# Deeper look-ahead for the row transposes: four row slots sharing the transpose bank, split fields narrowed to 28–31, six product buffers

A Trainium2 kernel in raw Bass, reviewed for correctness before it was run.

## The reference

~~~python
import numpy as np
import jax
import jax.numpy as jnp
def _softmax(x, axis=-1):
    return jax.nn.softmax(x, axis=axis)
def _gelu(x):
    return jax.nn.gelu(x, approximate=True)
def _silu(x):
    return jax.nn.silu(x)
def _sigmoid(x):
    return jax.nn.sigmoid(x)
def _layernorm(x, axis=-1, eps=1e-05):
    m = jnp.mean(x, axis=axis, keepdims=True)
    v = jnp.var(x, axis=axis, keepdims=True)
    return (x - m) / jnp.sqrt(v + eps)
def _scatter_add(tgt, idx, src, axis=0):
    return tgt.at[idx].add(src)
def _segment_sum(src, seg, n):
    return jax.ops.segment_sum(src, seg, n)
kernel_name = 'mk_dlrm_tower_d1_rec_r8_60fe41'
def setup_inputs(seed: int=0):
    np.random.seed(seed)
    _w = jnp.asarray
    def _rec_inputs():
        import jax
        import jax.numpy as jnp
        _tk = jax.random.key(seed)
        dense_ctx = jax.random.normal(jax.random.fold_in(_tk, 190), (512, 16), jnp.float32)
        ids = jnp.stack([jax.random.randint(jax.random.fold_in(_tk, 200 + f), (512,), 0, v, jnp.int32) for f, v in enumerate([12500, 12500, 12500, 125000, 1000, 12500, 1250, 1000, 1250, 1250, 12500, 1000, 1250, 125000, 125000, 1000, 1000, 12500, 12500, 1000, 12500, 1000, 1250, 1000, 1250, 1250, 1250, 1000, 1000, 1250, 1000, 1000])], axis=1)
        tbl_0 = 0.05 * jax.random.normal(jax.random.fold_in(_tk, 500 + 0), (12500, 64), jnp.float32)
        tbl_1 = 0.05 * jax.random.normal(jax.random.fold_in(_tk, 500 + 1), (12500, 64), jnp.float32)
        tbl_2 = 0.05 * jax.random.normal(jax.random.fold_in(_tk, 500 + 2), (12500, 64), jnp.float32)
        tbl_3 = 0.05 * jax.random.normal(jax.random.fold_in(_tk, 500 + 3), (125000, 64), jnp.float32)
        tbl_4 = 0.05 * jax.random.normal(jax.random.fold_in(_tk, 500 + 4), (1000, 64), jnp.float32)
        tbl_5 = 0.05 * jax.random.normal(jax.random.fold_in(_tk, 500 + 5), (12500, 64), jnp.float32)
        tbl_6 = 0.05 * jax.random.normal(jax.random.fold_in(_tk, 500 + 6), (1250, 64), jnp.float32)
        tbl_7 = 0.05 * jax.random.normal(jax.random.fold_in(_tk, 500 + 7), (1000, 64), jnp.float32)
        tbl_8 = 0.05 * jax.random.normal(jax.random.fold_in(_tk, 500 + 8), (1250, 64), jnp.float32)
        tbl_9 = 0.05 * jax.random.normal(jax.random.fold_in(_tk, 500 + 9), (1250, 64), jnp.float32)
        tbl_10 = 0.05 * jax.random.normal(jax.random.fold_in(_tk, 500 + 10), (12500, 64), jnp.float32)
        tbl_11 = 0.05 * jax.random.normal(jax.random.fold_in(_tk, 500 + 11), (1000, 64), jnp.float32)
        tbl_12 = 0.05 * jax.random.normal(jax.random.fold_in(_tk, 500 + 12), (1250, 64), jnp.float32)
        tbl_13 = 0.05 * jax.random.normal(jax.random.fold_in(_tk, 500 + 13), (125000, 64), jnp.float32)
        tbl_14 = 0.05 * jax.random.normal(jax.random.fold_in(_tk, 500 + 14), (125000, 64), jnp.float32)
        tbl_15 = 0.05 * jax.random.normal(jax.random.fold_in(_tk, 500 + 15), (1000, 64), jnp.float32)
        tbl_16 = 0.05 * jax.random.normal(jax.random.fold_in(_tk, 500 + 16), (1000, 64), jnp.float32)
        tbl_17 = 0.05 * jax.random.normal(jax.random.fold_in(_tk, 500 + 17), (12500, 64), jnp.float32)
        tbl_18 = 0.05 * jax.random.normal(jax.random.fold_in(_tk, 500 + 18), (12500, 64), jnp.float32)
        tbl_19 = 0.05 * jax.random.normal(jax.random.fold_in(_tk, 500 + 19), (1000, 64), jnp.float32)
        tbl_20 = 0.05 * jax.random.normal(jax.random.fold_in(_tk, 500 + 20), (12500, 64), jnp.float32)
        tbl_21 = 0.05 * jax.random.normal(jax.random.fold_in(_tk, 500 + 21), (1000, 64), jnp.float32)
        tbl_22 = 0.05 * jax.random.normal(jax.random.fold_in(_tk, 500 + 22), (1250, 64), jnp.float32)
        tbl_23 = 0.05 * jax.random.normal(jax.random.fold_in(_tk, 500 + 23), (1000, 64), jnp.float32)
        tbl_24 = 0.05 * jax.random.normal(jax.random.fold_in(_tk, 500 + 24), (1250, 64), jnp.float32)
        tbl_25 = 0.05 * jax.random.normal(jax.random.fold_in(_tk, 500 + 25), (1250, 64), jnp.float32)
        tbl_26 = 0.05 * jax.random.normal(jax.random.fold_in(_tk, 500 + 26), (1250, 64), jnp.float32)
        tbl_27 = 0.05 * jax.random.normal(jax.random.fold_in(_tk, 500 + 27), (1000, 64), jnp.float32)
        tbl_28 = 0.05 * jax.random.normal(jax.random.fold_in(_tk, 500 + 28), (1000, 64), jnp.float32)
        tbl_29 = 0.05 * jax.random.normal(jax.random.fold_in(_tk, 500 + 29), (1250, 64), jnp.float32)
        tbl_30 = 0.05 * jax.random.normal(jax.random.fold_in(_tk, 500 + 30), (1000, 64), jnp.float32)
        tbl_31 = 0.05 * jax.random.normal(jax.random.fold_in(_tk, 500 + 31), (1000, 64), jnp.float32)
        _rk = jax.random.fold_in(_tk, 7)
        W_top1 = 0.0606339 * jax.random.normal(jax.random.fold_in(_tk, 801), (272, 512), jnp.float32)
        W_top2 = 0.0441942 * jax.random.normal(jax.random.fold_in(_tk, 802), (512, 256), jnp.float32)
        W_top3 = 0.0625 * jax.random.normal(jax.random.fold_in(_tk, 803), (256, 1), jnp.float32)
        b_top1 = jnp.zeros((512,), jnp.float32)
        b_top2 = jnp.zeros((256,), jnp.float32)
        return (dense_ctx, ids, tbl_0, tbl_1, tbl_2, tbl_3, tbl_4, tbl_5, tbl_6, tbl_7, tbl_8, tbl_9, tbl_10, tbl_11, tbl_12, tbl_13, tbl_14, tbl_15, tbl_16, tbl_17, tbl_18, tbl_19, tbl_20, tbl_21, tbl_22, tbl_23, tbl_24, tbl_25, tbl_26, tbl_27, tbl_28, tbl_29, tbl_30, tbl_31, W_top1, b_top1, W_top2, b_top2, W_top3)
    dense_ctx, ids, tbl_0, tbl_1, tbl_2, tbl_3, tbl_4, tbl_5, tbl_6, tbl_7, tbl_8, tbl_9, tbl_10, tbl_11, tbl_12, tbl_13, tbl_14, tbl_15, tbl_16, tbl_17, tbl_18, tbl_19, tbl_20, tbl_21, tbl_22, tbl_23, tbl_24, tbl_25, tbl_26, tbl_27, tbl_28, tbl_29, tbl_30, tbl_31, W_top1, b_top1, W_top2, b_top2, W_top3 = _rec_inputs()
    def _L0_rec_setup():
        import jax, jax.numpy as jnp
        import numpy as np
        EMB_DIM = 64
        NUM_FIELDS = 32
        NUM_PAIRS = NUM_FIELDS * (NUM_FIELDS - 1) // 2
        D1 = 256
        BATCH = 256
        key = jax.random.key(seed)
        k1, k2, k3 = jax.random.split(key, 3)
        feat_emb = jax.random.normal(k1, (BATCH, NUM_FIELDS, EMB_DIM), dtype=jnp.float32)
        lim_k = float(np.sqrt(6.0 / (EMB_DIM + EMB_DIM)))
        kernel = jax.random.uniform(k2, (EMB_DIM, NUM_PAIRS, EMB_DIM), minval=-lim_k, maxval=lim_k, dtype=jnp.float32)
        lim_w = float(np.sqrt(6.0 / (NUM_PAIRS + D1)))
        W = jax.random.uniform(k3, (D1, NUM_PAIRS), minval=-lim_w, maxval=lim_w, dtype=jnp.float32)
        b = jnp.zeros((D1,), dtype=jnp.float32)
        return {'feat_emb': feat_emb, 'kernel': kernel, 'W': W, 'b': b}
    _L0_rec_all = _L0_rec_setup()
    _L0_rec_in = {k: v for k, v in _L0_rec_all.items() if k in ('kernel', 'W', 'b')}
    del _L0_rec_all
    return {'dense_ctx': dense_ctx, 'ids': ids, 'tbl_0': tbl_0, 'tbl_1': tbl_1, 'tbl_2': tbl_2, 'tbl_3': tbl_3, 'tbl_4': tbl_4, 'tbl_5': tbl_5, 'tbl_6': tbl_6, 'tbl_7': tbl_7, 'tbl_8': tbl_8, 'tbl_9': tbl_9, 'tbl_10': tbl_10, 'tbl_11': tbl_11, 'tbl_12': tbl_12, 'tbl_13': tbl_13, 'tbl_14': tbl_14, 'tbl_15': tbl_15, 'tbl_16': tbl_16, 'tbl_17': tbl_17, 'tbl_18': tbl_18, 'tbl_19': tbl_19, 'tbl_20': tbl_20, 'tbl_21': tbl_21, 'tbl_22': tbl_22, 'tbl_23': tbl_23, 'tbl_24': tbl_24, 'tbl_25': tbl_25, 'tbl_26': tbl_26, 'tbl_27': tbl_27, 'tbl_28': tbl_28, 'tbl_29': tbl_29, 'tbl_30': tbl_30, 'tbl_31': tbl_31, 'W_top1': W_top1, 'b_top1': b_top1, 'W_top2': W_top2, 'b_top2': b_top2, 'W_top3': W_top3, 'L0_rec_kernel': _L0_rec_in['kernel'], 'L0_rec_W': _L0_rec_in['W'], 'L0_rec_b': _L0_rec_in['b']}
def reference(dense_ctx, ids, tbl_0, tbl_1, tbl_2, tbl_3, tbl_4, tbl_5, tbl_6, tbl_7, tbl_8, tbl_9, tbl_10, tbl_11, tbl_12, tbl_13, tbl_14, tbl_15, tbl_16, tbl_17, tbl_18, tbl_19, tbl_20, tbl_21, tbl_22, tbl_23, tbl_24, tbl_25, tbl_26, tbl_27, tbl_28, tbl_29, tbl_30, tbl_31, W_top1, b_top1, W_top2, b_top2, W_top3, L0_rec_kernel, L0_rec_W, L0_rec_b):
    import jax
    import jax.numpy as jnp
    def _L0_rec_ref(feat_emb, kernel, W, b):
        import jax, jax.numpy as jnp
        import numpy as np
        EMB_DIM = 64
        NUM_FIELDS = 32
        NUM_PAIRS = NUM_FIELDS * (NUM_FIELDS - 1) // 2
        D1 = 256
        BATCH = 256
        num_fields = feat_emb.shape[1]
        rows, cols = np.triu_indices(num_fields, k=1)
        p = feat_emb[:, rows, :]
        q = feat_emb[:, cols, :]
        pij = jnp.einsum('bpe,dpe,bpd->bp', p, kernel, q)
        return pij @ W.T + b
    e = jnp.stack([tbl_0[ids[:, 0]], tbl_1[ids[:, 1]], tbl_2[ids[:, 2]], tbl_3[ids[:, 3]], tbl_4[ids[:, 4]], tbl_5[ids[:, 5]], tbl_6[ids[:, 6]], tbl_7[ids[:, 7]], tbl_8[ids[:, 8]], tbl_9[ids[:, 9]], tbl_10[ids[:, 10]], tbl_11[ids[:, 11]], tbl_12[ids[:, 12]], tbl_13[ids[:, 13]], tbl_14[ids[:, 14]], tbl_15[ids[:, 15]], tbl_16[ids[:, 16]], tbl_17[ids[:, 17]], tbl_18[ids[:, 18]], tbl_19[ids[:, 19]], tbl_20[ids[:, 20]], tbl_21[ids[:, 21]], tbl_22[ids[:, 22]], tbl_23[ids[:, 23]], tbl_24[ids[:, 24]], tbl_25[ids[:, 25]], tbl_26[ids[:, 26]], tbl_27[ids[:, 27]], tbl_28[ids[:, 28]], tbl_29[ids[:, 29]], tbl_30[ids[:, 30]], tbl_31[ids[:, 31]]], axis=1)
    z = _L0_rec_ref(e, L0_rec_kernel, L0_rec_W, L0_rec_b)
    z = z.reshape(z.shape[0], -1)
    h = jnp.concatenate([z, dense_ctx], axis=1)
    h = jnp.maximum(h @ W_top1 + b_top1, 0.0)
    h = jnp.maximum(h @ W_top2 + b_top2, 0.0)
    y = h @ W_top3
    return y
_drawn_inputs = setup_inputs
def setup_inputs(seed=0):
    import zlib
    import numpy as np
    out = dict(_drawn_inputs(seed))
    spreads = {'b_top1': (0.0, 0.1), 'b_top2': (0.0, 0.1), 'L0_rec_b': (0.0, 0.1)}
    factors = {'tbl_0': 3.303,
     'tbl_1': 3.068,
     'tbl_2': 3.264,
     'tbl_3': 3.445,
     'tbl_4': 3.634,
     'tbl_5': 3.196,
     'tbl_6': 3.033,
     'tbl_7': 3.08,
     'tbl_8': 3.29,
     'tbl_9': 2.954,
     'tbl_10': 3.424,
     'tbl_11': 3.242,
     'tbl_12': 3.258,
     'tbl_13': 3.309,
     'tbl_14': 3.125,
     'tbl_15': 3.443,
     'tbl_16': 3.553,
     'tbl_17': 3.222,
     'tbl_18': 3.258,
     'tbl_19': 2.949,
     'tbl_20': 3.085,
     'tbl_21': 3.588,
     'tbl_22': 3.633,
     'tbl_23': 3.117,
     'tbl_24': 3.357,
     'tbl_25': 3.181,
     'tbl_26': 3.339,
     'tbl_27': 3.3,
     'tbl_28': 3.416,
     'tbl_29': 3.548,
     'tbl_30': 3.248,
     'tbl_31': 3.337}
    for name, (base, spread) in spreads.items():
        noise = np.random.default_rng([zlib.crc32(name.encode()), seed]).standard_normal(out[name].shape)
        drawn = base * np.exp(spread * noise) if base else spread * noise
        out[name] = jnp.asarray(drawn.astype(out[name].dtype))
    for name, factor in factors.items():
        out[name] = (out[name] * factor).astype(out[name].dtype)
    return out
~~~

## The kernel before

This version passed the check below.

~~~python
from contextlib import ExitStack
import concourse.bass as bass
from concourse import mybir
FIELDS, DIM = 32, 64
PAIRS = FIELDS * (FIELDS - 1) // 2
PAIR_SPLIT = 4
PBLOCK = PAIRS // PAIR_SPLIT
BATCH, ROWS = 512, 128
TILES = BATCH // ROWS
STEPS = TILES // 2
D1, CTX, H1, H2 = 256, 16, 512, 256
SPLIT_FROM = 26
PREPS = FIELDS // 2
WHOLE_PREPS = SPLIT_FROM // 2
ACT_SHARE = 0.42
POOL_UNITS = ()
GATHERS = 4
GATHER_AT = (0, 1, 2, 3, 4, 5, 6, 7)
POOL_LEVELS = (32, 16, 8)
POOL_LAG = 5
KCHUNK = 32 * DIM
ROWS_LAG = 1
RAW_BUFFERS = 3
def first_column(j):
    return (j // 2) * (j // 2 - 1) * DIM if j % 2 == 0 else (j // 2) ** 2 * DIM
def first_split_column(j):
    return (j * (j - 1) - SPLIT_FROM * (SPLIT_FROM - 1)) // 2 * DIM
KCOLS = first_column(SPLIT_FROM + 1)
KCHUNKS = -(-KCOLS // KCHUNK)
SPLIT_COLS = first_split_column(FIELDS)
def cut_units():
    units = []
    for j in range(1, FIELDS):
        parts = 1 if j <= 16 else 2 if j < FIELDS - 2 else 3
        edges = [j * c // parts for c in range(parts + 1)]
        units += [(j, a, b - a) for a, b in zip(edges, edges[1:])]
    return units
UNITS_OF = cut_units()
UNITS = len(UNITS_OF)
SEED = 2 * UNITS
T_BUFFERS = 3
PRODUCT_BUFFERS = 8
assert UNITS % T_BUFFERS == 0 and UNITS % PRODUCT_BUFFERS == 0
TAIL_STAGES = 5
TAIL_AFTER = (14, 20, 26, 32, 38)
def act_pairs(u):
    return 0 if u in POOL_UNITS else max(1, round(UNITS_OF[u][2] * ACT_SHARE))
def sums_behind(u):
    own = [u - 1] if u > 1 and u - 1 not in POOL_UNITS else []
    pooled = [u - POOL_LAG] if u - POOL_LAG in POOL_UNITS else []
    return own + pooled + ([u] if u == UNITS - 1 else [])
DVE_ORDER = [v for u in range(UNITS) for v in sums_behind(u)]
ACT_ORDER = [u for u in range(UNITS) if u not in POOL_UNITS]
assert sorted(DVE_ORDER) == list(range(1, UNITS)) and POOL_LAG < PRODUCT_BUFFERS
def summed(order, u):
    if u < 0:
        return summed(order, u + UNITS) - len(order)
    while u >= 0 and u not in order:
        u -= 1
    return order.index(u) + 1 if u >= 0 else 0
def prep_begun_by(u):
    prep = UNITS_OF[u][0] // 2
    return prep if u == 0 or UNITS_OF[u - 1][0] // 2 != prep else None
def last_unit(prep):
    return max(u for u, (j, *_) in enumerate(UNITS_OF) if j // 2 <= prep)
def slot_free(prep):
    whole = prep < WHOLE_PREPS
    same = [p for p in (range(WHOLE_PREPS) if whole else range(WHOLE_PREPS, PREPS)) if p % 2 == prep % 2]
    before = same.index(prep) - 1
    return last_unit(same[before]) + 1 - (UNITS if before < 0 else 0)
def doublings(tiles, prep):
    same = [p for p in range(WHOLE_PREPS, PREPS) if p % 2 == prep % 2]
    return tiles * len(same) + same.index(prep) + 1
SPLIT_BEFORE = {6 + 2 * (j - SPLIT_FROM): j for j in range(SPLIT_FROM, FIELDS)}
def build(nc, tables, ids, k_cols, k_twice, w_pairs, b_pairs, ctx_t, w1, b1, w2, b2, w3, y):
    f32, f32r, i32 = mybir.dt.float32, mybir.dt.float32r, mybir.dt.int32
    ALU, ACT, AX = mybir.AluOpType, mybir.ActivationFunctionType, mybir.AxisListType
    ctx = ExitStack()
    with ctx:
        def sb(name, shape, dt=f32):
            return ctx.enter_context(nc.sbuf_tensor(name, shape, dt))
        def sem(name):
            return ctx.enter_context(nc.semaphore(name))
        k_sb = sb("k_sb", [128, KCOLS])
        ids_sb = sb("ids_sb", [ROWS, TILES + 1, FIELDS], i32)
        rows_id = [sb(f"rows_id{h}", [ROWS, FIELDS], i32) for h in range(2)]
        emb = [sb(f"emb{h}", [ROWS, FIELDS * DIM]) for h in range(2)]
        emb_parts = [[sb(f"emb_parts{s}{p}", [128, 2, ROWS], f32r) for p in range(2)] for s in range(2)]
        k_raw = [sb(f"k_raw{r}", [128, (FIELDS - 1) * DIM]) for r in range(RAW_BUFFERS)]
        k_split = sb("k_split", [128, SPLIT_COLS], f32r)
        emb_t = [[sb(f"emb_t{s}{p}", [128, ROWS]) for p in range(2)] for s in range(2)]
        product = [sb(f"product{g}", [ROWS, 16, DIM]) for g in range(PRODUCT_BUFFERS)]
        pij = [sb(f"pij{h}", [ROWS, PAIRS]) for h in range(2)]
        pij_t = sb("pij_t", [PBLOCK, PAIR_SPLIT, ROWS])
        z_t = sb("z_t", [128, D1 // 128, ROWS])
        h1_t = sb("h1_t", [128, H1 // 128, ROWS])
        h2_t = sb("h2_t", [128, H2 // 128, ROWS])
        y_row = sb("y_row", [1, ROWS + BATCH])
        ident = sb("ident", [128, 128])
        w_pairs_sb = sb("w_pairs_sb", [PBLOCK, PAIR_SPLIT, D1])
        b_pairs_sb = sb("b_pairs_sb", [128, D1 // 128])
        ctx_sb = sb("ctx_sb", [CTX, ROWS + BATCH])
        w1z_sb = sb("w1z_sb", [128, D1 // 128, H1])
        w1c_sb = sb("w1c_sb", [CTX, H1])
        b1_sb = sb("b1_sb", [128, H1 // 128])
        w2_sb = sb("w2_sb", [128, H1 // 128, H2])
        b2_sb = sb("b2_sb", [128, H2 // 128])
        w3_sb = sb("w3_sb", [128, H2 // 128])
        t_ps = [ctx.enter_context(nc.psum_tensor(f"t_ps{p}", [ROWS, 16, DIM], f32))
                for p in range(T_BUFFERS)]
        emb_ps = ctx.enter_context(nc.psum_tensor("emb_ps", [128, 512], f32))
        tail_ps = ctx.enter_context(nc.psum_tensor("tail_ps", [128, 512], f32))
        ids_loaded = sem("ids_loaded")
        ids_copied = sem("ids_copied")
        gathered = [[sem(f"gathered{h}_{m}") for m in range(FIELDS // 2)] for h in range(2)]
        k_loaded = [sem(f"k_loaded{c}") for c in range(KCHUNKS)]
        raw_loaded = [sem(f"raw_loaded{r}") for r in range(RAW_BUFFERS)]
        k_hi_ready = sem("k_hi_ready")
        k_split_ready = sem("k_split_ready")
        emb_hi_ready = sem("emb_hi_ready")
        pool_added = sem("pool_added")
        weights_loaded = sem("weights_loaded")
        zeroed = sem("zeroed")
        ident_ready = sem("ident_ready")
        emb_in_psum = sem("emb_in_psum")
        emb_copied = sem("emb_copied")
        rows_doubled = [sem(f"rows_doubled{s}") for s in range(2)]
        t_ready = sem("t_ready")
        product_ready = sem("product_ready")
        act_summed = sem("act_summed")
        dve_summed = sem("dve_summed")
        tail_mm = sem("tail_mm")
        tail_out = sem("tail_out")
        y_stored = sem("y_stored")
        gathers_begun = sem("gathers_begun")
        WEIGHTS = [(w_pairs_sb[:, :, :], w_pairs), (b_pairs_sb[:, :], b_pairs),
                   (w1z_sb[:, :, :], w1[0:D1, :].rearrange("(c p) o -> p c o", p=128)),
                   (ctx_sb[:, :], ctx_t), (w1c_sb[:, :], w1[D1:D1 + CTX, :]), (b1_sb[:, :], b1),
                   (w2_sb[:, :, :], w2.rearrange("(c p) o -> p c o", p=128)),
                   (b2_sb[:, :], b2), (w3_sb[:, :], w3)]
        block = ctx.enter_context(nc.Block())
        @block.sync
        def _(sp):
            sp.dma_start(ids_sb[:, 0:TILES, :], ids.rearrange("(t b) f -> b t f", b=ROWS)).then_inc(ids_loaded, 16)
            for c in range(KCHUNKS):
                if c >= 1:
                    sp.wait_ge(gathered[0][c - 1], 32)
                cols = slice(c * KCHUNK, min((c + 1) * KCHUNK, KCOLS))
                sp.dma_start(k_sb[:, cols], k_cols[:, cols]).then_inc(k_loaded[c], 16)
            sp.wait_ge(gathered[0][FIELDS // 2 - 4], 32)
            for to, of in WEIGHTS:
                sp.dma_start(to, of).then_inc(weights_loaded, 16)
            with sp.Fori(0, STEPS) as step:
                for h in range(2):
                    for prep in range(WHOLE_PREPS, PREPS):
                        slot = prep % 2
                        sp.wait_ge(emb_copied, SEED + (step * 2 + h) * PREPS + prep + 1)
                        for p in range(2):
                            own, other = slice(p * DIM, (p + 1) * DIM), slice((1 - p) * DIM, (2 - p) * DIM)
                            parts = emb_parts[slot][p]
                            sp.dma_start(parts[other, :, :].bitcast(f32), parts[own, :, :].bitcast(f32))\
                              .then_inc(rows_doubled[slot], 16)
            sp.wait_ge(tail_out, SEED + (TILES + 1) * TAIL_STAGES)
            sp.dma_start(y, y_row[:, ROWS:ROWS + BATCH]).then_inc(y_stored, 16)
            sp.wait_ge(y_stored, 16)
        @block.gpsimd
        def _(pool):
            pool.memset(ident[:, :], 0.0).then_inc(ident_ready, 1)
            pool.wait_ge(ident_ready, 1)
            pool.affine_select(out=ident[:, :], in_=ident[:, :], compare_op=ALU.not_equal, fill=1.0,
                               base=0, pattern=[[-1, 128]], channel_multiplier=1).then_inc(ident_ready, 1)
            pool.wait_ge(ids_loaded, 16)
            def begin_gathers(step, h):
                pool.wait_ge(product_ready, SEED + (step * 2 + h - 1) * UNITS)
                pool.tensor_copy(rows_id[h][:, :], ids_sb[:, bass.ds(step * 2 + h, 1), :]
                                 if not isinstance(step, int) else ids_sb[:, step * 2 + h, :])\
                    .then_inc(ids_copied, 1)
                pool.wait_ge(ids_copied, step * 2 + h + 1)
                pool.sem_inc(gathers_begun, 1)
            def gather(h, fields):
                for f in fields:
                    pool.indirect_dma_start(
                        emb[h][:, f * DIM:(f + 1) * DIM], None, tables[f],
                        bass.IndirectOffsetOnAxis(rows_id[h][:, f:f + 1], 0),
                    ).then_inc(gathered[h][f // 2], 16)
            def add_products(step, h, u):
                tile, n = step * 2 + h, UNITS_OF[u][2]
                pool.wait_ge(product_ready, SEED + tile * UNITS + u + 1)
                for c, left in enumerate(POOL_LEVELS):
                    begun = (tile * len(POOL_UNITS) + POOL_UNITS.index(u)) * len(POOL_LEVELS) + c
                    terms = product[u % PRODUCT_BUFFERS]
                    if c > 0:
                        pool.wait_ge(pool_added, begun)
                    pool.tensor_tensor(terms[:, 0:n, 0:left], terms[:, 0:n, 0:left],
                                       terms[:, 0:n, left:2 * left], ALU.add).then_inc(pool_added, 1)
            begin_gathers(0, 0)
            gather(0, range(FIELDS))
            with pool.Fori(0, STEPS) as step:
                for h in range(2):
                    if h == 0:
                        begin_gathers(step, 1)
                    else:
                        with pool.If(step < STEPS - 1):
                            begin_gathers(step + 1, 0)
                    for u in range(UNITS):
                        if u in GATHER_AT:
                            c = GATHER_AT.index(u) * GATHERS
                            if h == 0:
                                gather(1, range(c, c + GATHERS))
                            else:
                                with pool.If(step < STEPS - 1):
                                    gather(0, range(c, c + GATHERS))
                        if u in POOL_UNITS:
                            add_products(step, h, u)
        @block.tensor
        def _(pe):
            pe.wait_ge(ident_ready, 2)
            pe.wait_ge(zeroed, 5)
            def transpose_rows(step, h, prep):
                pe.wait_ge(emb_copied, SEED + (step * 2 + h) * PREPS + prep)
                pe.wait_ge(gathered[h][prep], (step + 1) * 32)
                rows = emb[h][:, 2 * prep * DIM:(2 * prep + 2) * DIM]
                pe.transpose(emb_ps[:, 0:ROWS], rows, ident[:, :]).then_inc(emb_in_psum, 1)
            def tail(tile, before, stage):
                pe.wait_ge(tail_out, SEED + tile * TAIL_STAGES + stage)
                if stage == 0:
                    pe.wait_ge(dve_summed, SEED + tile * len(DVE_ORDER))
                    pe.wait_ge(act_summed, SEED + tile * len(ACT_ORDER))
                    for c in range(PAIR_SPLIT):
                        done = pe.transpose(tail_ps[0:PBLOCK, c * ROWS:(c + 1) * ROWS],
                                            pij[before][:, c * PBLOCK:(c + 1) * PBLOCK], ident[:, :])
                if stage == 1:
                    pe.wait_ge(weights_loaded, 16 * len(WEIGHTS))
                    for o in range(D1 // 128):
                        for c in range(PAIR_SPLIT):
                            done = pe.matmul(tail_ps[:, o * ROWS:(o + 1) * ROWS],
                                             w_pairs_sb[:, c, o * 128:(o + 1) * 128], pij_t[:, c, :],
                                             start=c == 0, stop=c == PAIR_SPLIT - 1)
                if stage == 2:
                    for o in range(H1 // 128):
                        for c in range(D1 // 128):
                            pe.matmul(tail_ps[:, o * ROWS:(o + 1) * ROWS],
                                      w1z_sb[:, c, o * 128:(o + 1) * 128], z_t[:, c, :],
                                      start=c == 0, stop=False)
                        done = pe.matmul(tail_ps[:, o * ROWS:(o + 1) * ROWS],
                                         w1c_sb[:, o * 128:(o + 1) * 128],
                                         ctx_sb[:, bass.ds(tile * ROWS, ROWS)],
                                         start=False, stop=True)
                if stage == 3:
                    for o in range(H2 // 128):
                        for c in range(H1 // 128):
                            done = pe.matmul(tail_ps[:, o * ROWS:(o + 1) * ROWS],
                                             w2_sb[:, c, o * 128:(o + 1) * 128], h1_t[:, c, :],
                                             start=c == 0, stop=c == H1 // 128 - 1)
                if stage == 4:
                    for c in range(H2 // 128):
                        done = pe.matmul(tail_ps[0:1, 0:ROWS], w3_sb[:, c:c + 1], h2_t[:, c, :],
                                         start=c == 0, stop=c == H2 // 128 - 1)
                done.then_inc(tail_mm, 1)
            with pe.Fori(0, STEPS) as step:
                for h in range(2):
                    transpose_rows(step, h, 0)
                    for u, (j, i0, n) in enumerate(UNITS_OF):
                        prep = prep_begun_by(u)
                        if prep is not None:
                            if prep + 1 < PREPS:
                                transpose_rows(step, h, prep + 1)
                            if prep < WHOLE_PREPS:
                                pe.wait_ge(emb_copied, SEED + (step * 2 + h) * PREPS + prep + 1)
                            else:
                                pe.wait_ge(rows_doubled[prep % 2], doublings(step * 2 + h, prep) * 32)
                        pe.wait_ge(product_ready, SEED + (step * 2 + h) * UNITS + u + 1 - T_BUFFERS)
                        banks = [(a, min(8, n - a)) for a in range(0, n, 8)]
                        if j < SPLIT_FROM:
                            at = first_column(j) + i0 * DIM
                            for c in range(at // KCHUNK, (at + n * DIM - 1) // KCHUNK + 1):
                                pe.wait_ge(k_loaded[c], 16)
                            for a, w in banks:
                                done = pe.matmul(t_ps[u % T_BUFFERS][:, a:a + w, :],
                                                 emb_t[j // 2 % 2][j % 2][:, :],
                                                 k_sb[:, at + a * DIM:at + (a + w) * DIM],
                                                 start=True, stop=True)
                        else:
                            at = first_split_column(j) + i0 * DIM
                            pe.wait_ge(k_split_ready, j - SPLIT_FROM + 1)
                            for part in range(2):
                                for a, w in banks:
                                    done = pe.matmul(t_ps[u % T_BUFFERS][:, a:a + w, :],
                                                     emb_parts[j // 2 % 2][j % 2][:, part, :],
                                                     k_split[:, at + a * DIM:at + (a + w) * DIM],
                                                     start=part == 0, stop=part == 1)
                        done.then_inc(t_ready, 1)
                        if u in TAIL_AFTER:
                            tail(step * 2 + h, 1 - h, TAIL_AFTER.index(u))
            for stage in range(TAIL_STAGES):
                tail(TILES, 1, stage)
        @block.vector
        def _(dve):
            for s in range(2):
                for p in range(2):
                    dve.memset(emb_t[s][p][(1 - p) * DIM:(2 - p) * DIM, :], 0.0).then_inc(zeroed, 1)
            dve.memset(pij[1][:, :], 0.0).then_inc(zeroed, 1)
            def sum_products(step, h, u):
                j, i0, n = UNITS_OF[u]
                tile, n = step * 2 + h, n - act_pairs(u)
                terms = product[u % PRODUCT_BUFFERS][:, 0:n, :]
                if u in POOL_UNITS:
                    done = (tile * len(POOL_UNITS) + POOL_UNITS.index(u) + 1) * len(POOL_LEVELS)
                    dve.wait_ge(pool_added, done)
                    terms = product[u % PRODUCT_BUFFERS][:, 0:n, 0:POOL_LEVELS[-1]]
                dve.wait_ge(product_ready, SEED + tile * UNITS + u + 1)
                q = j * (j - 1) // 2 + i0
                dve.tensor_reduce(pij[h][:, q:q + n], terms, AX.X, ALU.add).then_inc(dve_summed, 1)
            def split_kernel(j):
                c, at = j - SPLIT_FROM, first_split_column(j)
                dve.wait_ge(k_hi_ready, c + 1)
                low = k_split[DIM:2 * DIM, at:at + j * DIM]
                dve.tensor_tensor(low, k_raw[c % RAW_BUFFERS][DIM:2 * DIM, 0:j * DIM],
                                  low.bitcast(f32), ALU.subtract).then_inc(k_split_ready, 1)
            def split_rows(step, h, prep):
                dve.wait_ge(emb_hi_ready, (step * 2 + h) * (PREPS - WHOLE_PREPS) + prep - WHOLE_PREPS + 1)
                for p in range(2):
                    parts, own = emb_parts[prep % 2][p], slice(p * DIM, (p + 1) * DIM)
                    done = dve.tensor_tensor(parts[own, 1, :], emb_ps[own, 0:ROWS],
                                             parts[own, 0, :].bitcast(f32), ALU.subtract)
                done.then_inc(emb_copied, 1)
            with dve.Fori(0, STEPS) as step:
                for h in range(2):
                    dve.wait_ge(tail_mm, SEED + (step * 2 + h - 1) * TAIL_STAGES + 1)
                    for u, (j, i0, n) in enumerate(UNITS_OF):
                        if h == 0 and i0 == 0 and j - 1 in SPLIT_BEFORE:
                            with dve.If(step < 1):
                                split_kernel(SPLIT_BEFORE[j - 1])
                        tile, before = step * 2 + h, u - PRODUCT_BUFFERS
                        dve.wait_ge(t_ready, SEED + tile * UNITS + u + 1)
                        dve.wait_ge(act_summed, SEED + tile * len(ACT_ORDER) + summed(ACT_ORDER, before))
                        dve.wait_ge(dve_summed, SEED + tile * len(DVE_ORDER) + summed(DVE_ORDER, before))
                        dve.tensor_tensor(
                            product[u % PRODUCT_BUFFERS][:, 0:n, :], t_ps[u % T_BUFFERS][:, 0:n, :],
                            emb[h][:, i0 * DIM:(i0 + n) * DIM].rearrange("p (i e) -> p i e", e=DIM),
                            ALU.mult).then_inc(product_ready, 1)
                        prep = prep_begun_by(u - ROWS_LAG) if u >= ROWS_LAG else None
                        if prep is not None and WHOLE_PREPS <= prep + 1 < PREPS:
                            split_rows(step, h, prep + 1)
                        for v in sums_behind(u):
                            sum_products(step, h, v)
        @block.scalar
        def _(act):
            for s in (product_ready, act_summed, dve_summed, t_ready, emb_copied, tail_mm, tail_out):
                act.nop().then_inc(s, SEED)
            def copy_rows(step, h, prep):
                tile = step * 2 + h
                act.wait_ge(emb_in_psum, tile * PREPS + prep + 1)
                act.wait_ge(t_ready, SEED + tile * UNITS + slot_free(prep))
                for p in range(2):
                    own = slice(p * DIM, (p + 1) * DIM)
                    to = emb_t[prep % 2][p][own, :] if prep < WHOLE_PREPS else emb_parts[prep % 2][p][own, 0, :]
                    done = act.copy(to, emb_ps[own, 0:ROWS])
                done.then_inc(emb_copied if prep < WHOLE_PREPS else emb_hi_ready, 1)
            def load_raw(c):
                at, cols = first_split_column(SPLIT_FROM + c), (SPLIT_FROM + c) * DIM
                act.dma_start(k_raw[c % RAW_BUFFERS][:, 0:cols], k_twice[:, at:at + cols])\
                   .then_inc(raw_loaded[c % RAW_BUFFERS], 16)
            def split_kernel(j):
                c, at = j - SPLIT_FROM, first_split_column(j)
                act.wait_ge(raw_loaded[c % RAW_BUFFERS], 16 * (c // RAW_BUFFERS + 1))
                act.copy(k_split[:, at:at + j * DIM], k_raw[c % RAW_BUFFERS][:, 0:j * DIM]).then_inc(k_hi_ready, 1)
                if c >= 1 and j + RAW_BUFFERS - 1 < FIELDS:
                    act.wait_ge(k_split_ready, c)
                    load_raw(c + RAW_BUFFERS - 1)
            def sum_products(step, h, u):
                j, i0, n = UNITS_OF[u]
                act.wait_ge(product_ready, SEED + (step * 2 + h) * UNITS + u + 1)
                q = j * (j - 1) // 2 + i0
                for i in range(n - act_pairs(u), n):
                    terms = product[u % PRODUCT_BUFFERS][:, i, :]
                    done = act.activation(terms, terms, ACT.Copy, accum_out=pij[h][:, q + i:q + i + 1])
                done.then_inc(act_summed, 1)
            for c in range(RAW_BUFFERS):
                load_raw(c)
            def tail(tile, stage):
                act.wait_ge(tail_mm, SEED + tile * TAIL_STAGES + stage + 1)
                if stage == 0:
                    done = act.copy(pij_t[:, :, :].rearrange("q c b -> q (c b)"), tail_ps[0:PBLOCK, :])
                if stage == 1:
                    act.wait_ge(weights_loaded, 16 * len(WEIGHTS))
                    for o in range(D1 // 128):
                        done = act.activation(z_t[:, o, :], tail_ps[:, o * ROWS:(o + 1) * ROWS],
                                              ACT.Identity, bias=b_pairs_sb[:, o:o + 1])
                if stage == 2:
                    for o in range(H1 // 128):
                        done = act.activation(h1_t[:, o, :], tail_ps[:, o * ROWS:(o + 1) * ROWS],
                                              ACT.Relu, bias=b1_sb[:, o:o + 1])
                if stage == 3:
                    for o in range(H2 // 128):
                        done = act.activation(h2_t[:, o, :], tail_ps[:, o * ROWS:(o + 1) * ROWS],
                                              ACT.Relu, bias=b2_sb[:, o:o + 1])
                if stage == 4:
                    done = act.copy(y_row[:, bass.ds(tile * ROWS, ROWS)] if not isinstance(tile, int) else
                                    y_row[:, tile * ROWS:(tile + 1) * ROWS], tail_ps[0:1, 0:ROWS])
                done.then_inc(tail_out, 1)
            with act.Fori(0, STEPS) as step:
                for h in range(2):
                    copy_rows(step, h, 0)
                    for u, (j, i0, n) in enumerate(UNITS_OF):
                        prep = prep_begun_by(u)
                        if h == 0 and i0 == 0 and j in SPLIT_BEFORE:
                            with act.If(step < 1):
                                split_kernel(SPLIT_BEFORE[j])
                        if prep is not None and prep + 1 < PREPS:
                            copy_rows(step, h, prep + 1)
                        if u not in POOL_UNITS:
                            sum_products(step, h, u)
                        if u in TAIL_AFTER:
                            tail(step * 2 + h, TAIL_AFTER.index(u))
            for stage in range(TAIL_STAGES):
                tail(TILES, stage)
def kernel(dense_ctx, ids, W_top1, b_top1, W_top2, b_top2, W_top3, L0_rec_kernel, L0_rec_W, L0_rec_b,
           **tbl):
    import numpy as np
    import concourse.bacc as bacc
    from concourse.bass_utils import run_bass_kernel_spmd
    def columns(v):
        return np.ascontiguousarray(np.asarray(v).reshape(-1, 128).T)
    i, j = np.triu_indices(FIELDS, k=1)
    number = {(int(a), int(b)): p for p, (a, b) in enumerate(zip(i, j))}
    order = [number[a, b] for b in range(FIELDS) for a in range(b)]
    kern = np.asarray(L0_rec_kernel)[:, order, :].reshape(DIM, PAIRS * DIM)
    k_cols = np.zeros((128, KCOLS), kern.dtype)
    for f in range(1, SPLIT_FROM):
        at, q, half = first_column(f), f * (f - 1) // 2 * DIM, f % 2 * DIM
        k_cols[half:half + DIM, at:at + f * DIM] = kern[:, q:q + f * DIM]
    k_twice = np.concatenate([kern[:, SPLIT_FROM * (SPLIT_FROM - 1) // 2 * DIM:]] * 2)
    w_pairs = np.asarray(L0_rec_W)[:, order].T.reshape(PAIR_SPLIT, PBLOCK, D1).transpose(1, 0, 2)
    ctx_t = np.zeros((CTX, ROWS + BATCH), np.asarray(dense_ctx).dtype)
    ctx_t[:, ROWS:] = np.asarray(dense_ctx).T
    arrays = {f"tbl_{f}": np.asarray(tbl[f"tbl_{f}"]) for f in range(FIELDS)}
    arrays |= {
        "ids": np.asarray(ids), "k_cols": k_cols, "k_twice": k_twice, "w_pairs": np.ascontiguousarray(w_pairs),
        "b_pairs": columns(L0_rec_b), "ctx_t": ctx_t,
        "w1": np.asarray(W_top1), "b1": columns(b_top1), "w2": np.asarray(W_top2),
        "b2": columns(b_top2), "w3": columns(W_top3),
    }
    nc = bacc.Bacc("TRN2", target_bir_lowering=False, num_devices=1)
    given = {name: nc.dram_tensor(name, a.shape, mybir.dt.from_np(a.dtype), kind="ExternalInput").ap()
             for name, a in arrays.items()}
    y = nc.dram_tensor("y", (1, BATCH), mybir.dt.float32, kind="ExternalOutput").ap()
    tables = [given.pop(f"tbl_{f}") for f in range(FIELDS)]
    build(nc, tables, *given.values(), y)
    got = run_bass_kernel_spmd(nc, [arrays], core_ids=[0])
    return got.results[0]["y"].reshape(BATCH, 1)
~~~

## The change

The change lets the tensor engine transpose embedding rows two field pairs ahead of their use, across tile boundaries as well, so that matmuls no longer wait on a fresh transpose and copy. Four row slots replace two in SBUF (`emb_t`, `emb_parts`), and four replace one in the transpose bank `emb_ps`, where `in_bank(prep)` gives each slot its own 128 columns. The vector engine's part of the row preparation gets its own counter, `emb_split`. The split float32r path now covers only fields 28 to 31, and six product buffers instead of eight make room.

~~~diff
--- before.py
+++ after.py
@@ -8,11 +8,14 @@
 BATCH, ROWS = 512, 128
 TILES = BATCH // ROWS
 STEPS = TILES // 2
 D1, CTX, H1, H2 = 256, 16, 512, 256
-SPLIT_FROM = 26
+SPLIT_FROM = 28
 PREPS = FIELDS // 2
+ROW_SLOTS = 4
+AHEAD = 2
 WHOLE_PREPS = SPLIT_FROM // 2
+SPLIT_PREPS = PREPS - WHOLE_PREPS
 ACT_SHARE = 0.42
 POOL_UNITS = ()
 GATHERS = 4
 GATHER_AT = (0, 1, 2, 3, 4, 5, 6, 7)
@@ -38,9 +41,9 @@
 UNITS_OF = cut_units()
 UNITS = len(UNITS_OF)
 SEED = 2 * UNITS
 T_BUFFERS = 3
-PRODUCT_BUFFERS = 8
+PRODUCT_BUFFERS = 6
 assert UNITS % T_BUFFERS == 0 and UNITS % PRODUCT_BUFFERS == 0
 TAIL_STAGES = 5
 TAIL_AFTER = (14, 20, 26, 32, 38)
 def act_pairs(u):
@@ -64,13 +67,15 @@
 def last_unit(prep):
     return max(u for u, (j, *_) in enumerate(UNITS_OF) if j // 2 <= prep)
 def slot_free(prep):
     whole = prep < WHOLE_PREPS
-    same = [p for p in (range(WHOLE_PREPS) if whole else range(WHOLE_PREPS, PREPS)) if p % 2 == prep % 2]
+    same = [p for p in (range(WHOLE_PREPS) if whole else range(WHOLE_PREPS, PREPS)) if p % ROW_SLOTS == prep % ROW_SLOTS]
     before = same.index(prep) - 1
     return last_unit(same[before]) + 1 - (UNITS if before < 0 else 0)
+def in_bank(prep):
+    return slice(prep % ROW_SLOTS * ROWS, (prep % ROW_SLOTS + 1) * ROWS)
 def doublings(tiles, prep):
-    same = [p for p in range(WHOLE_PREPS, PREPS) if p % 2 == prep % 2]
+    same = [p for p in range(WHOLE_PREPS, PREPS) if p % ROW_SLOTS == prep % ROW_SLOTS]
     return tiles * len(same) + same.index(prep) + 1
 SPLIT_BEFORE = {6 + 2 * (j - SPLIT_FROM): j for j in range(SPLIT_FROM, FIELDS)}
 def build(nc, tables, ids, k_cols, k_twice, w_pairs, b_pairs, ctx_t, w1, b1, w2, b2, w3, y):
     f32, f32r, i32 = mybir.dt.float32, mybir.dt.float32r, mybir.dt.int32
@@ -84,12 +89,12 @@
         k_sb = sb("k_sb", [128, KCOLS])
         ids_sb = sb("ids_sb", [ROWS, TILES + 1, FIELDS], i32)
         rows_id = [sb(f"rows_id{h}", [ROWS, FIELDS], i32) for h in range(2)]
         emb = [sb(f"emb{h}", [ROWS, FIELDS * DIM]) for h in range(2)]
-        emb_parts = [[sb(f"emb_parts{s}{p}", [128, 2, ROWS], f32r) for p in range(2)] for s in range(2)]
+        emb_parts = [[sb(f"emb_parts{s}{p}", [128, 2, ROWS], f32r) for p in range(2)] for s in range(ROW_SLOTS)]
         k_raw = [sb(f"k_raw{r}", [128, (FIELDS - 1) * DIM]) for r in range(RAW_BUFFERS)]
         k_split = sb("k_split", [128, SPLIT_COLS], f32r)
-        emb_t = [[sb(f"emb_t{s}{p}", [128, ROWS]) for p in range(2)] for s in range(2)]
+        emb_t = [[sb(f"emb_t{s}{p}", [128, ROWS]) for p in range(2)] for s in range(ROW_SLOTS)]
         product = [sb(f"product{g}", [ROWS, 16, DIM]) for g in range(PRODUCT_BUFFERS)]
         pij = [sb(f"pij{h}", [ROWS, PAIRS]) for h in range(2)]
         pij_t = sb("pij_t", [PBLOCK, PAIR_SPLIT, ROWS])
         z_t = sb("z_t", [128, D1 // 128, ROWS])
@@ -123,9 +128,10 @@
         zeroed = sem("zeroed")
         ident_ready = sem("ident_ready")
         emb_in_psum = sem("emb_in_psum")
         emb_copied = sem("emb_copied")
-        rows_doubled = [sem(f"rows_doubled{s}") for s in range(2)]
+        emb_split = sem("emb_split")
+        rows_doubled = [sem(f"rows_doubled{s}") for s in range(ROW_SLOTS)]
         t_ready = sem("t_ready")
         product_ready = sem("product_ready")
         act_summed = sem("act_summed")
         dve_summed = sem("dve_summed")
@@ -152,10 +158,10 @@
                 sp.dma_start(to, of).then_inc(weights_loaded, 16)
             with sp.Fori(0, STEPS) as step:
                 for h in range(2):
                     for prep in range(WHOLE_PREPS, PREPS):
-                        slot = prep % 2
-                        sp.wait_ge(emb_copied, SEED + (step * 2 + h) * PREPS + prep + 1)
+                        slot = prep % ROW_SLOTS
+                        sp.wait_ge(emb_split, SEED + (step * 2 + h) * SPLIT_PREPS + prep - WHOLE_PREPS + 1)
                         for p in range(2):
                             own, other = slice(p * DIM, (p + 1) * DIM), slice((1 - p) * DIM, (2 - p) * DIM)
                             parts = emb_parts[slot][p]
                             sp.dma_start(parts[other, :, :].bitcast(f32), parts[own, :, :].bitcast(f32))\
@@ -214,14 +220,19 @@
                             add_products(step, h, u)
         @block.tensor
         def _(pe):
             pe.wait_ge(ident_ready, 2)
-            pe.wait_ge(zeroed, 5)
+            pe.wait_ge(zeroed, 2 * ROW_SLOTS + 1)
             def transpose_rows(step, h, prep):
-                pe.wait_ge(emb_copied, SEED + (step * 2 + h) * PREPS + prep)
+                tile, before = (step * 2 + h, prep - ROW_SLOTS) if prep >= ROW_SLOTS else \
+                               (step * 2 + h - 1, prep - ROW_SLOTS + PREPS)
+                if before < WHOLE_PREPS:
+                    pe.wait_ge(emb_copied, SEED + tile * WHOLE_PREPS + before + 1)
+                else:
+                    pe.wait_ge(emb_split, SEED + tile * SPLIT_PREPS + before - WHOLE_PREPS + 1)
                 pe.wait_ge(gathered[h][prep], (step + 1) * 32)
                 rows = emb[h][:, 2 * prep * DIM:(2 * prep + 2) * DIM]
-                pe.transpose(emb_ps[:, 0:ROWS], rows, ident[:, :]).then_inc(emb_in_psum, 1)
+                pe.transpose(emb_ps[:, in_bank(prep)], rows, ident[:, :]).then_inc(emb_in_psum, 1)
             def tail(tile, before, stage):
                 pe.wait_ge(tail_out, SEED + tile * TAIL_STAGES + stage)
                 if stage == 0:
                     pe.wait_ge(dve_summed, SEED + tile * len(DVE_ORDER))
@@ -256,38 +267,44 @@
                     for c in range(H2 // 128):
                         done = pe.matmul(tail_ps[0:1, 0:ROWS], w3_sb[:, c:c + 1], h2_t[:, c, :],
                                          start=c == 0, stop=c == H2 // 128 - 1)
                 done.then_inc(tail_mm, 1)
+            for prep in range(AHEAD):
+                transpose_rows(0, 0, prep)
             with pe.Fori(0, STEPS) as step:
                 for h in range(2):
-                    transpose_rows(step, h, 0)
                     for u, (j, i0, n) in enumerate(UNITS_OF):
                         prep = prep_begun_by(u)
                         if prep is not None:
-                            if prep + 1 < PREPS:
-                                transpose_rows(step, h, prep + 1)
+                            if prep + AHEAD < PREPS:
+                                transpose_rows(step, h, prep + AHEAD)
+                            elif h == 0:
+                                transpose_rows(step, 1, prep + AHEAD - PREPS)
+                            else:
+                                with pe.If(step < STEPS - 1):
+                                    transpose_rows(step + 1, 0, prep + AHEAD - PREPS)
                             if prep < WHOLE_PREPS:
-                                pe.wait_ge(emb_copied, SEED + (step * 2 + h) * PREPS + prep + 1)
+                                pe.wait_ge(emb_copied, SEED + (step * 2 + h) * WHOLE_PREPS + prep + 1)
                             else:
-                                pe.wait_ge(rows_doubled[prep % 2], doublings(step * 2 + h, prep) * 32)
+                                pe.wait_ge(rows_doubled[prep % ROW_SLOTS], doublings(step * 2 + h, prep) * 32)
                         pe.wait_ge(product_ready, SEED + (step * 2 + h) * UNITS + u + 1 - T_BUFFERS)
                         banks = [(a, min(8, n - a)) for a in range(0, n, 8)]
                         if j < SPLIT_FROM:
                             at = first_column(j) + i0 * DIM
                             for c in range(at // KCHUNK, (at + n * DIM - 1) // KCHUNK + 1):
                                 pe.wait_ge(k_loaded[c], 16)
                             for a, w in banks:
                                 done = pe.matmul(t_ps[u % T_BUFFERS][:, a:a + w, :],
-                                                 emb_t[j // 2 % 2][j % 2][:, :],
+                                                 emb_t[j // 2 % ROW_SLOTS][j % 2][:, :],
                                                  k_sb[:, at + a * DIM:at + (a + w) * DIM],
                                                  start=True, stop=True)
                         else:
                             at = first_split_column(j) + i0 * DIM
                             pe.wait_ge(k_split_ready, j - SPLIT_FROM + 1)
                             for part in range(2):
                                 for a, w in banks:
                                     done = pe.matmul(t_ps[u % T_BUFFERS][:, a:a + w, :],
-                                                     emb_parts[j // 2 % 2][j % 2][:, part, :],
+                                                     emb_parts[j // 2 % ROW_SLOTS][j % 2][:, part, :],
                                                      k_split[:, at + a * DIM:at + (a + w) * DIM],
                                                      start=part == 0, stop=part == 1)
                         done.then_inc(t_ready, 1)
                         if u in TAIL_AFTER:
@@ -295,9 +312,9 @@
             for stage in range(TAIL_STAGES):
                 tail(TILES, 1, stage)
         @block.vector
         def _(dve):
-            for s in range(2):
+            for s in range(ROW_SLOTS):
                 for p in range(2):
                     dve.memset(emb_t[s][p][(1 - p) * DIM:(2 - p) * DIM, :], 0.0).then_inc(zeroed, 1)
             dve.memset(pij[1][:, :], 0.0).then_inc(zeroed, 1)
             def sum_products(step, h, u):
@@ -317,14 +334,14 @@
                 low = k_split[DIM:2 * DIM, at:at + j * DIM]
                 dve.tensor_tensor(low, k_raw[c % RAW_BUFFERS][DIM:2 * DIM, 0:j * DIM],
                                   low.bitcast(f32), ALU.subtract).then_inc(k_split_ready, 1)
             def split_rows(step, h, prep):
-                dve.wait_ge(emb_hi_ready, (step * 2 + h) * (PREPS - WHOLE_PREPS) + prep - WHOLE_PREPS + 1)
+                dve.wait_ge(emb_hi_ready, (step * 2 + h) * SPLIT_PREPS + prep - WHOLE_PREPS + 1)
                 for p in range(2):
-                    parts, own = emb_parts[prep % 2][p], slice(p * DIM, (p + 1) * DIM)
-                    done = dve.tensor_tensor(parts[own, 1, :], emb_ps[own, 0:ROWS],
+                    parts, own = emb_parts[prep % ROW_SLOTS][p], slice(p * DIM, (p + 1) * DIM)
+                    done = dve.tensor_tensor(parts[own, 1, :], emb_ps[own, in_bank(prep)],
                                              parts[own, 0, :].bitcast(f32), ALU.subtract)
-                done.then_inc(emb_copied, 1)
+                done.then_inc(emb_split, 1)
             with dve.Fori(0, STEPS) as step:
                 for h in range(2):
                     dve.wait_ge(tail_mm, SEED + (step * 2 + h - 1) * TAIL_STAGES + 1)
                     for u, (j, i0, n) in enumerate(UNITS_OF):
@@ -339,24 +356,25 @@
                             product[u % PRODUCT_BUFFERS][:, 0:n, :], t_ps[u % T_BUFFERS][:, 0:n, :],
                             emb[h][:, i0 * DIM:(i0 + n) * DIM].rearrange("p (i e) -> p i e", e=DIM),
                             ALU.mult).then_inc(product_ready, 1)
                         prep = prep_begun_by(u - ROWS_LAG) if u >= ROWS_LAG else None
-                        if prep is not None and WHOLE_PREPS <= prep + 1 < PREPS:
-                            split_rows(step, h, prep + 1)
+                        if prep is not None and WHOLE_PREPS <= prep + AHEAD < PREPS:
+                            split_rows(step, h, prep + AHEAD)
                         for v in sums_behind(u):
                             sum_products(step, h, v)
         @block.scalar
         def _(act):
-            for s in (product_ready, act_summed, dve_summed, t_ready, emb_copied, tail_mm, tail_out):
+            for s in (product_ready, act_summed, dve_summed, t_ready, emb_copied, emb_split, tail_mm, tail_out):
                 act.nop().then_inc(s, SEED)
             def copy_rows(step, h, prep):
                 tile = step * 2 + h
                 act.wait_ge(emb_in_psum, tile * PREPS + prep + 1)
                 act.wait_ge(t_ready, SEED + tile * UNITS + slot_free(prep))
                 for p in range(2):
                     own = slice(p * DIM, (p + 1) * DIM)
-                    to = emb_t[prep % 2][p][own, :] if prep < WHOLE_PREPS else emb_parts[prep % 2][p][own, 0, :]
-                    done = act.copy(to, emb_ps[own, 0:ROWS])
+                    to = emb_t[prep % ROW_SLOTS][p][own, :] if prep < WHOLE_PREPS \
+                        else emb_parts[prep % ROW_SLOTS][p][own, 0, :]
+                    done = act.copy(to, emb_ps[own, in_bank(prep)])
                 done.then_inc(emb_copied if prep < WHOLE_PREPS else emb_hi_ready, 1)
             def load_raw(c):
                 at, cols = first_split_column(SPLIT_FROM + c), (SPLIT_FROM + c) * DIM
                 act.dma_start(k_raw[c % RAW_BUFFERS][:, 0:cols], k_twice[:, at:at + cols])\
@@ -398,18 +416,25 @@
                 if stage == 4:
                     done = act.copy(y_row[:, bass.ds(tile * ROWS, ROWS)] if not isinstance(tile, int) else
                                     y_row[:, tile * ROWS:(tile + 1) * ROWS], tail_ps[0:1, 0:ROWS])
                 done.then_inc(tail_out, 1)
+            for prep in range(AHEAD):
+                copy_rows(0, 0, prep)
             with act.Fori(0, STEPS) as step:
                 for h in range(2):
-                    copy_rows(step, h, 0)
                     for u, (j, i0, n) in enumerate(UNITS_OF):
                         prep = prep_begun_by(u)
                         if h == 0 and i0 == 0 and j in SPLIT_BEFORE:
                             with act.If(step < 1):
                                 split_kernel(SPLIT_BEFORE[j])
-                        if prep is not None and prep + 1 < PREPS:
-                            copy_rows(step, h, prep + 1)
+                        if prep is not None:
+                            if prep + AHEAD < PREPS:
+                                copy_rows(step, h, prep + AHEAD)
+                            elif h == 0:
+                                copy_rows(step, 1, prep + AHEAD - PREPS)
+                            else:
+                                with act.If(step < STEPS - 1):
+                                    copy_rows(step + 1, 0, prep + AHEAD - PREPS)
                         if u not in POOL_UNITS:
                             sum_products(step, h, u)
                         if u in TAIL_AFTER:
                             tail(step * 2 + h, TAIL_AFTER.index(u))
~~~

## The check

The check is the build for the chip, then a run in the instruction-level simulator with its race detector on. The run must end, and the outputs must be finite and agree with the reference within bounds. The ways it can end:

A. it passes
B. a data race: two accesses to the same memory (SBUF, PSUM or DRAM) that nothing orders, a PSUM bank conflict among them
C. a semaphore race: a wait that different increments can meet, or an increment or clear that is not ordered with a wait and can change what the wait sees
D. deadlock or hang: instructions wait on each other for ever, whether the build finds the cycle, the simulator stops, or the run times out
E. NaN or inf turns up in an output or on the way
F. wrong values: finite, but they differ from the reference by more than the check allows
G. a read of memory that was never written or still holds another tile's data, or an access out of bounds
H. the build refuses the kernel: no space, an operand or instruction that the hardware rules do not allow, or a check of the builder such as low-precision accumulation
I. the chip stops the program with an error

## The review, before the run

Constants: UNITS = 16 + 26 + 6 = 48, SEED = 96, WHOLE_PREPS = 14, SPLIT_PREPS = 2. 48 divides by 3 and by 6, so the assert on `T_BUFFERS` and `PRODUCT_BUFFERS` holds.

**Space.** KCOLS is 196·64 = 12544 and SPLIT_COLS is 118·64 = 7552. Per partition the SBUF sum is about 188 KB, against about 197 KB before, so it fits. PSUM is 6 + 1 + 1 = 8 banks, as before.

**Row counters.** ACT adds 14 to `emb_copied` per tile and DVE adds 2 to `emb_split`. ACT seeds both.
- Prep 0 of tile 0 waits `emb_copied` ≥ 96−14+13 = 95, and prep 1 waits 96. Preps 2 and 3 wait `emb_split` ≥ 95 and 96. The seed meets all four.
- Later preps wait for prep−4 of their own tile.
- `emb_in_psum` stays tile·16+prep+1, because PE and ACT both take the next tile's preps 0 and 1 at preps 14 and 15. Both skip them in the last tile.
- `zeroed` receives 8 + 1 = 9, which equals `2 * ROW_SLOTS + 1`.
- `doublings` gives one round of 32 per tile on slots 2 and 3. Safe.

**SBUF row slots.** `slot_free` now groups preps by four. Prep 0 of the next tile waits for unit 33 (prep 12), and prep 1 waits for unit 37 (prep 13). `emb_parts` slots 2 and 3 are rewritten only after units 41 and 47 of the previous tile. Safe.

**Split kernel.** SPLIT_BEFORE is {6:28, 8:29, 10:30, 12:31}. The only reload is c = 3 into `k_raw[0]`, after `k_split_ready` ≥ 1, and its reader waits for 32. Host columns and device columns agree. Safe.

**Product buffers.** DVE at unit u waits for both sums of u−6. ACT's sum at u itself waits only for the product of unit u. No cycle found.

**Gathers.** The look-ahead transposes wait `gathered[h][prep]` for the right round. `emb[h]` is refilled only after the whole tile that used it. Pool issues without waiting on PE's look-ahead. Safe.

**Numerics.** Fields 26 and 27 move to the plain fp32 path. The hi/lo scheme for 28–31 is unchanged. Safe.

**emb_ps, the least trusted place.** It is `[128, 512]` fp32, which is 2 KiB per partition and exactly one bank. All four `in_bank` slices lie in that bank, on the same 128 partitions.

The old code waited for the copy of prep−1 before transposing prep, so PE never wrote the bank while ACT or DVE read it. The new wait covers only prep−4. That protects the 128 columns, but not the bank.

Take prep 3's start at unit 5, where PE writes T(5) into columns 128–255.
- PE has waited for `emb_copied` up to the copy of prep 2 and for products 0 and 1.
- ACT reads prep 3 (columns 384–511) at its unit 1 and prep 4 (columns 0–127) at its unit 3.
- The wait for prep 3's copy comes only after T(5) in PE's program. Products 0 and 1 need no ACT sum of this tile.
- So nothing orders `act.copy(to, emb_ps[own, in_bank(prep)])` against `pe.transpose(emb_ps[:, in_bank(prep)], ...)`.

The prologue has the same gap: T(1) waits only for the seed and its gather, not for the copy of prep 0.

On DVE, `split_rows` for prep 14 runs after product 31. PE's T(15) at unit 34 has waited only for products through 30, so that pair is unordered too. ACT's and DVE's reads are mutually ordered through `emb_hi_ready` and `product_ready`.

The Trainium skill's PSUM page says that two engines on one bank and quadrant at once collide even at disjoint columns, and that guarding must be by bank, not by address. ACT's copies trail PE by a few units, so overlap in the steady state is plausible. A detector that judges PSUM by bank must report this. One that judges only bytes would let it through, and nothing else found here would fail.

Chances: A 24%, B 67%, C 2%, D 2%, E 1%, F 1%, G 1%, H 1%, I 1%.

Forecast: B

## The result

The version failed with a data race.

~~~text
PsumBankConflict: PSUM bank conflict (core 0): Activation READ(emb_ps) and the earlier PE WRITE(emb_ps) both use PSUM bank 6, partitions 0-31, and nothing orders them: the earlier instruction is PE instruction #2 and engine Activation is only synchronized with PE instructions through #1. Two engines may not access one 2048-byte PSUM bank within the same 32-partition quadrant at the same time, reads included and whether or not their bytes overlap (here partitions 0-127 on PE and 0-63 on Activation): the bank is one single-ported RAM per partition and the hardware does not arbitrate. On trn2 the NEFF runs to completion and NRT reports TRAINIUM_NC_ERROR_TYPE_PSUM_COLLISION (NRT_EXEC_COMPLETED_WITH_ERR, code 1004), a colliding read can return corrupted data and a colliding Activation or DVE write is mostly dropped; measured for every pairing of a PE write, an Activation read or write and a DVE read or write in one block, clean across quadrants and across banks. Order the two with a semaphore wait, or put them on different banks. (neuron-cc's scheduler fences such pairs, in a pass concourse does not run; Tile serializes the accesses to each PSUM bank.)
Prior Instruction I-508 :  PE Matmult wait:S[gathered0_1]>=32 out=[dt.float32@emb_ps_set+128:[[512, 128], [1, 128]]] in=[dt.float32@ident_set:[[128, 128], [1, 128]], dt.float32@emb0_set+128:[[2048, 128], [1, 128]]] start_tensor_calc=True stop_tensor_calc=True is_transpose=True tile_size=(128, 128) tile_position=(0, 0)  update:S[emb_in_psum]++1
Current Instruction I-2637 : ACT TensorCopy wait:S[t_ready]>=82 out=[dt.float32@emb_t00_set:[[128, 64], [1, 128]]] in=[dt.float32@emb_ps_set:[[512, 64], [1, 128]]] 
~~~

## Why

**The fault.** `emb_ps` is `[128, 512]` in fp32, which is 2048 bytes per partition and one whole PSUM bank. The message calls it bank 6. The new `in_bank(prep)` divides that bank into four slices of 128 columns, all on the same 128 partitions. The tensor engine's guard was then relaxed to match the slices: `tile, before = (step * 2 + h, prep - ROW_SLOTS) if prep >= ROW_SLOTS else` and its two waits hold a transpose back only until the slice's previous occupant has been read. Columns are separate, but the bank is still shared.

The previous version waited with `pe.wait_ge(emb_copied, SEED + (step * 2 + h) * PREPS + prep)`. There the transpose of row pair `prep` came after the readers of `prep - 1`, so writes and reads of the bank alternated.

**How the message comes about.** The reported pair is in the new prologue.
- PE runs `for prep in range(AHEAD): transpose_rows(0, 0, prep)`. For prep 1, `before` is 1 − 4 + 16 = 13 and `tile` is −1. The wait is therefore `emb_copied` ≥ 96 − 14 + 13 + 1 = 96.
- ACT's opening `act.nop().then_inc(s, SEED)` supplies 96. After that, the one wait left between PE's first transpose and this one is `gathered0_1` ≥ 32. The printed write matches it: input `emb0_set+128`, output `emb_ps_set+128`.
- ACT runs `copy_rows(0, 0, 0)`. It waits for `emb_in_psum` ≥ 1, which the first transpose satisfies. It also waits for `t_ready` ≥ 96 + 34 − 48 = 82, as printed, which the seed satisfies. It then reads `emb_ps_set` from column 0 on partitions 0–63.

ACT therefore knows of PE work through instruction #1 only, while PE instruction #2 writes the same bank. Nothing makes #2 wait for the copy, and nothing makes the copy wait for #2.

The loop body has the same gap, by reading. At unit 5, PE's transpose of prep 5 has waited for copies through prep 2, but not for those of preps 3 and 4. At unit 34, the transpose of prep 15 is not ordered after DVE's `split_rows` for prep 14. The printed output holds one report, and these pairs are not in it.

**Smallest repair (not run).** Guard the bank instead of the slice. In `transpose_rows`, take `before` as `prep - 1` in the same tile. For prep 0, take `PREPS - 1` in the previous tile. Keep the choice between `emb_copied` and `emb_split`.
- Prep 0 of tile 0 then waits for `emb_split` ≥ 96 − 2 + 2 = 96, which the seed gives.
- Prep 1 waits for `emb_copied` ≥ 97, which is ACT's prologue copy.
- At the start of prep P, the transpose of P + 2 waits for the readers of P + 1. ACT copies P + 1 at its first unit of P − 1, and DVE splits it one unit after that. The matmuls that both depend on have already been issued by PE, so no cycle shows by reading.

By reading, this removes the conflict: each PE write is then ordered after every earlier read of the bank, and each read already waits for its own transpose through `emb_in_psum`. The two-ahead order of issue and the four SBUF slots remain, but transposes no longer overlap reads of the bank. Separate banks are not available as a remedy: three `t_ps` tensors of two banks each, plus `emb_ps` and `tail_ps`, fill all eight.

The move of `SPLIT_FROM` to 28, the six product buffers and the `emb_split` counter are not the cause of the reported pair.

**Not settled.** No run shows whether the repaired version passes, what it costs in time, or whether a later fault is hidden behind this one.

## On a chip

It could do harm on a chip: the Trainium skill's PSUM page reports a TensorE write overlapping a ScalarE read in one bank and quadrant as a collision even at disjoint columns, with status 1004 and mostly wrong data for the reader. The tool message agrees on the collision and the status, and says that a colliding read "can return corrupted data". Harm needs the two accesses to overlap in time, and no chip run of this kernel is shown.

## The review in hindsight

The forecast was right. The deciding step was to size `emb_ps` at "2 KiB per partition and exactly one bank" and then compare the old wait with the new one: "That protects the 128 columns, but not the bank." The counts behind it hold.

The review led with unit 5 inside the loop and gave the prologue one sentence: "T(1) waits only for the seed and its gather, not for the copy of prep 0." That sentence describes exactly the reported pair. The seed had already been worked out under Row counters (prep 1 waits 96, and the seed meets it). Putting the two together and leading with the prologue would have named the reported pair directly, since the prologue runs before any unit.

The 24% left for a pass rested on a detector that "judges only bytes". That was a question about the tool, not about the code, and the check's own list bears on it: ending B counts "a PSUM bank conflict among them".

## What to carry to other kernels

When one PSUM tensor is cut into slots so that one engine can write ahead while another reads, work out the bytes per partition: two engines that access slots within one 2 KiB bank and the same 32-partition quadrant at the same time still collide, even with disjoint columns. When a change replaces "wait for the previous reader" with "wait for the reader N slots back", check that the N slots lie in different banks or quadrants. Work the first trips out with the semaphore seeds, because a wait that the seed already meets orders nothing beyond the seed itself.
